# A change to a kernel

A Trainium2 kernel in raw Bass. Each change is traced through the code before it is run; then its result is given, and at the end why.

## The inputs

From the reference program:

~~~python
kernel_name = 'mk_macaron_d1_jaxref_r8_326379'
_drawn_inputs = setup_inputs
def setup_inputs(seed: int=0):
    np.random.seed(seed)
    _w = jnp.asarray
    def _L0_attn_setup():
        import jax, jax.numpy as jnp
        import numpy as np
        H = 16
        G = 4
        MAX_POS = 128
        key = jax.random.key(seed)
        ks = jax.random.split(key, 6)
        B, T, D = (8, 128, 128)
        hd = D // H
        s = 0.02
        return {'x': jax.random.normal(ks[0], (B, T, D), jnp.float32), 'Wq': jax.random.normal(ks[1], (D, D), jnp.float32) * s, 'Wk': jax.random.normal(ks[2], (hd * G, D), jnp.float32) * s, 'Wv': jax.random.normal(ks[3], (hd * G, D), jnp.float32) * s, 'Wo': jax.random.normal(ks[4], (D, D), jnp.float32) * s, 'E': jax.random.normal(ks[5], (2 * MAX_POS - 1, hd), jnp.float32) * s}
    _L0_attn_in = _L0_attn_setup()
    def _L0_ffn_setup():
        import jax, jax.numpy as jnp
        import numpy as np
        D_MODEL = 128
        M = 64
        INNER = 16
        key = jax.random.key(seed)
        ks = jax.random.split(key, 9)
        def init(k, shape, fan_in):
            bound = 1.0 / np.sqrt(fan_in)
            return jax.random.uniform(k, shape, jnp.float32, -bound, bound)
        x = jax.random.normal(ks[0], (16, 512, D_MODEL), dtype=jnp.float32)
        Win = init(ks[1], (D_MODEL, M), D_MODEL)
        bin_ = init(ks[2], (M,), D_MODEL)
        W1 = init(ks[3], (M, INNER), 1)
        b1 = init(ks[4], (M, INNER), 1)
        W2 = init(ks[5], (M, INNER), INNER)
        b2 = init(ks[6], (M,), INNER)
        Wout = init(ks[7], (M, D_MODEL), M)
        bout = init(ks[8], (D_MODEL,), M)
        return {'x': x, 'Win': Win, 'bin_': bin_, 'W1': W1, 'b1': b1, 'W2': W2, 'b2': b2, 'Wout': Wout, 'bout': bout}
    _L0_ffn_in = _L0_ffn_setup()
    _d = {'L0_attn_x': _L0_attn_in['x'], 'L0_attn_Wq': _L0_attn_in['Wq'], 'L0_attn_Wk': _L0_attn_in['Wk'], 'L0_attn_Wv': _L0_attn_in['Wv'], 'L0_attn_Wo': _L0_attn_in['Wo'], 'L0_attn_E': _L0_attn_in['E'], 'L0_ffn_Win': _L0_ffn_in['Win'], 'L0_ffn_bin_': _L0_ffn_in['bin_'], 'L0_ffn_W1': _L0_ffn_in['W1'], 'L0_ffn_b1': _L0_ffn_in['b1'], 'L0_ffn_W2': _L0_ffn_in['W2'], 'L0_ffn_b2': _L0_ffn_in['b2'], 'L0_ffn_Wout': _L0_ffn_in['Wout'], 'L0_ffn_bout': _L0_ffn_in['bout']}
    _x0 = _d['L0_attn_x']
    _d['L0_attn_x'] = jax.random.normal(jax.random.fold_in(jax.random.key(seed), 1), (2, 1024, 128), dtype=_x0.dtype)
    del _x0
    return _d
def setup_inputs(seed=0):
    import zlib
    import numpy as np
    out = dict(_drawn_inputs(seed))
    spreads = {}
    factors = {'L0_attn_Wq': 8.0,
     'L0_attn_Wk': 8.0,
     'L0_attn_Wv': 8.0,
     'L0_attn_Wo': 8.0,
     'L0_attn_E': 8.0,
     'L0_ffn_bin_': 8.0}
    for name, (base, spread) in spreads.items():
        noise = np.random.default_rng([zlib.crc32(name.encode()), seed]).standard_normal(out[name].shape)
        drawn = base * np.exp(spread * noise) if base else spread * noise
        out[name] = jnp.asarray(drawn.astype(out[name].dtype))
    for name, factor in factors.items():
        out[name] = (out[name] * factor).astype(out[name].dtype)
    return out
~~~

## The kernel

This version passes the check below. Parts that the changes do not touch are left out, as marked.

~~~python
from contextlib import ExitStack
import concourse.bass as bass
from concourse import mybir
F32 = mybir.dt.float32
BF16 = mybir.dt.bfloat16
ALU = mybir.AluOpType
ACT = mybir.ActivationFunctionType
AX_X = mybir.AxisListType.X
P = 128
B, T, D = 2, 1024, 128
H, G, HD = 16, 4, 8
REACH = 127
NE = 2 * REACH + 1
M, INNER = 64, 16
EPS = 1e-5
NT = B * T // P
QT = T // P
UNITS = B * H // 2
BANK = 512
NEAR = 3 * P
QEW = 256
SLOT = P + T * QEW + P
SETS = 3
QSETS = 5
KSETS = 2
QE_SLOTS = 4
HB = 64
Q_PART = (0, 0, 0, 1, 1, 2)
# ... lines 29 to 35 stand in the diff
ACT_ORDER = ((0, 9, 1, 2, 10, 3, 4, 11, 5, 6, 12, 7, 8),
             (0, 10, 1, 2, 11, 3, 4, 12, 5, 6, 13, 7, 8, 9),
# ... lines 38 to 47 left out
S_LEAD = 11
Q_LEAD = 26
M_LEAD = 3
Q_FIRST = 16
SLOTS = UNITS * QT
AT_SLOT = SLOTS - Q_LEAD
NORM_SLOT = SLOTS - S_LEAD - 1
XNT_SLOT = NORM_SLOT + 2
S_SLOT = XNT_SLOT + 1
RELU_SLOT = S_SLOT + 2
RELUS = (2, 2, 2, 2, 1, 1)
# ... lines 59 to 65 stand in the diff
    t_at, s_at, user = {}, {}, {}
    def t_entry(key, banks):
        i = len(t_at)
        bank = banks[turn[0] % len(banks)]
        turn[0] += 1
        t_at[key] = (i, bank, user.get(bank))
        user[bank] = ("t", i)
    def s_entry(key, bank):
        t = s_at[key] = (len(s_at), bank, user.get(bank))
        user[bank] = ("s", t[0])
    turn, s_turn = [0], [0]
    def s_next(key):
        s_entry(key, S_BANKS[s_turn[0] % 3])
        s_turn[0] += 1
# ... lines 80 to 86 stand in the diff
            t_entry(("at", n - AT_SLOT), banks)
        for t in range(4):
            if 0 <= n < SLOTS:
                t_entry(("exp", n, t), banks)
            if t == 3:
                if (n + M_LEAD) % QT == 0 and 0 <= n + M_LEAD < SLOTS:
                    s_next(("max", (n + M_LEAD) // QT))
                if n % QT == 1 and n > QT:
                    if n < XNT_SLOT:
# ... lines 96 to 133 left out
    quarter = j // 2
    return quarter, quarter % 2, 4 * (quarter // 2) + 2 * (j % 2)
def macaron_attention(nc, x, w_rows, w_channels, E_t, e_masks, k_shift, b_out, out):
    with ExitStack() as ctx:
        def sb(name, shape, dt):
# ... lines 139 to 146 stand in the diff
        x1 = sb("x1", [P, NT, D], F32)
        attn = sb("attn", [P, QT, B * D], F32)
# ... lines 149 to 155 stand in the diff
        w2_c = w_chan[:, 1 + 2 * INNER:1 + 3 * INNER]
        b2_c, wout = w_chan[:, 1 + 3 * INNER:2 + 3 * INNER], w_chan[:, 2 + 3 * INNER:]
        kshift = sb("kshift", [2 * G * HD, 1], F32)
        bout = sb("bout", [P, D], F32)
        minus_half = sb("minus_half", [P, NT], F32)
        zeros = sb("zeros", [2 * QE_SLOTS, P], F32)
        e_mask = sb("e_mask", [P, 3], F32)
        e_rows = sb("e_rows", [P, QEW], BF16)
        bias = sb("bias", [P, SETS, 2, QT, BANK], F32)
        q_set = sb("q_set", [P, QSETS, 2, T], BF16)
        k_set = sb("k_set", [P, KSETS, 2, T], BF16)
# ... lines 167 to 182 left out
        def part(i, cols, dt=F32):
            words = cols if dt == F32 else cols // 2
            v = room[i][:, used[i]:used[i] + words]
            used[i] += words
            assert used[i] <= 2 * QT * BANK
            return v if dt == F32 else v.bitcast(dt)
        def tiles(i, cols=QT * D):
            return part(i, cols).rearrange("p (t d) -> p t d", d=D)
        def parts3(i):
            return part(i, 3 * T, BF16).rearrange("p (s t) -> p s t", s=3)
        xn, xn_t, x_biased = [tiles(1), tiles(2)], [part(1, T), part(2, T)], [tiles(1), tiles(2)]
        x_in = [tiles(0), tiles(2)]
        hidden = qe_stage[:, 0].rearrange("p t w -> p (t w)").rearrange("p (j t) -> p j t", j=4)
        hidden_dve = part(1, ACT_UNITS * BANK).rearrange("p (j t) -> p j t", j=ACT_UNITS)
        hidden_own, h_pre = part(1, BANK), part(1, BANK)
        s_t, g_sum, g_t = [[part(1, BANK), late_rows[:, BANK * i:BANK * i + BANK]] for i in range(3)]
        stats = part(1, NT * 6).rearrange("p (t s) -> p t s", t=NT)
        mean_var = part(1, NT * 2).rearrange("p (t s) -> p t s", t=NT)
# ... lines 201 to 206 stand in the diff
        e_rel, e_rest = e_room[:, 0:QEW], e_room[:, QEW:2 * QEW]
        e_part = e_room[:, 2 * QEW:4 * QEW].bitcast(BF16)[:, 0:3 * QEW].rearrange("p (s w) -> p s w", s=3)
        q32 = [v.rearrange("p t d -> p (t d)") for v in xn]
        q_rest = [v.rearrange("p t d -> p (t d)") for v in x_in]
        k32 = [v.rearrange("p t d -> p (t d)")[0:2 * G * HD, :] for v in x_biased]
        k_rest = [v[0:2 * G * HD, :] for v in xn_t]
        x_loaded = [sem(f"x_loaded{c}") for c in range(2)]
        rows_loaded = sem("rows_loaded")
# ... lines 215 to 224 stand in the diff
        e_ready = sem("e_ready")
        pads_written = sem("pads_written")
# ... lines 227 to 229 left out
        rstd_ready = sem("rstd_ready")
        xn_ready = sem("xn_ready")
# ... lines 232 to 248 left out
        q_scaled = sem("q_scaled")
        k_shifted = sem("k_shifted")
        q_split_step = sem("q_split_step")
        k_split_step = sem("k_split_step")
        q_cut_by_act = sem("q_cut_by_act")
        q_rest_by_pool = sem("q_rest_by_pool")
        k_cut_by_act = sem("k_cut_by_act")
        k_rest_by_pool = sem("k_rest_by_pool")
        v_cleared = sem("v_cleared")
        v_ready = sem("v_ready")
        q_stored = sem("q_stored")
        k_stored = sem("k_stored")
        q_loaded = [sem(f"q_loaded{s}") for s in range(QSETS)]
        k_loaded = [sem(f"k_loaded{s}") for s in range(KSETS)]
# ... lines 263 to 283 left out
        x2_ready = sem("x2_ready")
# ... lines 285 to 296 stand in the diff
            return sum(len(order) for order in DVE_ORDER[:r])
# ... lines 298 to 300 left out
        def wait_bank(eng, entry):
            before = entry[2]
            if before is not None:
                eng.wait_ge(t_freed if before[0] == "t" else s_freed, before[1] + 1)
        @block.sync
# ... lines 306 to 350 stand in the diff
                for q in (h, h + 2):
                    wait(sp, bias_loaded[q], 16 * (u - QE_SLOTS + 1))
                z = 2 * (u % QE_SLOTS) + h
                dst = qe_dram[z, P:P + T * QEW].rearrange("(t p w) -> p t w", p=P, w=QEW)[:, 4 * half:4 * half + 4]
                sp.dma_start(dst, qe_stage[:, h, 4 * half:4 * half + 4, :]).then_inc(qe_stored[quarter], 16)
            def load_skewed(u, quarter):
                h, half = quarter % 2, quarter // 2
                for q in (h, h + 2):
                    sp.wait_ge(qe_stored[q], 16 * u + 16)
                if u >= SETS:
                    sp.wait_ge(t_filled, T_DONE[u - SETS])
                z = 2 * (u % QE_SLOTS) + h
                src = bass.AP(qe_dram.tensor, z * SLOT + P - 1 + 4 * half * P * QEW, [[QEW - 1, P], [P * QEW, 4], [1, NEAR]])
                sp.dma_start(bias[:, u % SETS, h, 4 * half:4 * half + 4, 0:NEAR], src).then_inc(bias_loaded[quarter], 16)
            def max_rows(u):
                sp.wait_ge(max_step, 3 * u + 3)
                for base in (0, HB):
# ... lines 368 to 403 stand in the diff
            for v in range(UNITS):
                if 1 <= v and v + 2 < UNITS:
                    for quarter in range(4):
                        load_skewed(v + 2, quarter)
                if v % 2 == 0 and 4 <= v + 2 < UNITS:
                    load_k((v + 2) // 2)
                if v + 4 < UNITS:
                    load_q(v + 4)
# ... lines 412 to 418 left out
            for c in range(4):
                sp.wait_ge(x_new, 4 + c + 1)
                sp.dma_start(out_dram[:, 4 * c:4 * c + 4, :], xn[c // 2][:, 4 * (c % 2):4 * (c % 2) + 4, :]).then_inc(out_stored, 16)
            sp.wait_ge(out_stored, 64)
        @block.gpsimd
        def _(pool):
            pool.memset(ident[:], 0.0).then_inc(ident_zero, 1)
            pool.wait_ge(ident_zero, 1)
            pool.affine_select(out=ident[:], in_=ident[:], compare_op=ALU.not_equal, fill=1.0, base=0,
# ... lines 428 to 434 stand in the diff
                    pool.wait_ge(var_ready, 2 * r + c + 1)
                    pool.tensor_tensor(rstd[:, cols], var_eps[:, cols], minus_half[:, cols], ALU.pow
                                       ).then_inc(rstd_ready, 1)
# ... lines 438 to 457 stand in the diff
                h, half = quarter % 2, quarter // 2
# ... lines 459 to 463 left out
            def fix(u, quarter):
                h, half = quarter % 2, quarter // 2
                rows = bias[:, u % SETS, h, 4 * half:4 * half + 4, :]
# ... lines 467 to 476 left out
                pool.tensor_tensor(right, right, kept.broadcast_to([P, right.shape[1], P]), ALU.subtract
                                   ).then_inc(bias_fixing, 1)
                pool.wait_ge(bias_fixing, 3 * number + 3)
                pool.affine_select(out=right, in_=right, compare_op=ALU.is_ge, fill=0.0, base=-1,
                                   pattern=[[0, right.shape[1]], [-1, P]], channel_multiplier=1).then_inc(bias_ready, 1)
            def clear_rest(i):
                pool.memset(bias[:, i, :, :, NEAR:BANK], 0.0).then_inc(rest_cleared, 1)
# ... lines 484 to 499 stand in the diff
            for quarter in range(4):
# ... lines 501 to 515 stand in the diff
            for v in range(UNITS):
                ahead = 1 <= v and v + 2 < UNITS
                for quarter in range(4):
                    if v + 3 < UNITS:
# ... lines 520 to 525 left out
            pool.wait_ge(t_filled, T_DONE[UNITS - 3])
# ... lines 527 to 529 left out
            pool.wait_ge(t_filled, T_DONE[UNITS - 2])
            x_biased_of(1, x1[:, QT:2 * QT, :])
        @block.scalar
        def _(act):
# ... lines 534 to 543 left out
            def relus(r, order):
                if order:
                    act.wait_ge(s_by_act, r + 1)
                    if r == 2:
                        for quarter in range(4):
                            act.wait_ge(qe_stored[quarter], 16 * UNITS)
                        act.wait_ge(q_last_ready, 4 * UNITS)
                for j in order:
                    if j < PE_UNITS[r]:
# ... lines 553 to 555 left out
                        dst, done = hidden[:, n % 4, :], h_by_act
                    else:
                        room_no = j - PE_UNITS[r]
                        if r:
                            act.wait_ge(g_step, dve_units_before(r - 1)
                                        + DVE_ORDER[r - 1].index(PE_UNITS[r - 1] + room_no) + 1)
# ... lines 562 to 582 stand in the diff
            relus(0, ACT_ORDER[0])
            xn_t_copy(1)
            s_copy(1)
# ... lines 586 to 592 stand in the diff
                u = j // QT
                quarter, h, qt = qe_tile(j % QT)
                act.wait_ge(t_filled, number + 1)
                wait(act, qe_stored[quarter], 16 * u)
                wait(act, q_last_ready, 4 * (u - 1) + quarter + 1)
                act.copy(qe_stage[:, h, qt:qt + 2, :].rearrange("p t w -> p (t w)"), ps[:, from_bank, :]).then_inc(t_freed, 1)
            def exponents(n, t):
# ... lines 600 to 603 left out
                act.activation(probs[:, 4 * (n % 2) + t, :], ps[:, from_bank, :], ACT.Exp).then_inc(t_freed, 1)
            def copy_out(u):
# ... lines 606 to 608 left out
                act.copy(o_raw[:], ps[:, OUT_BANK, :]).then_inc(o_copied, 1)
            def attention_rows(c):
                number, from_bank, _ = T_AT["at", c]
                act.wait_ge(t_filled, number + 1)
                dst = at_t[:, c * BANK:(c + 1) * BANK].rearrange("p (t e q) -> p e t q", t=4, e=2)
                act.copy(dst, ps[:, from_bank, :].rearrange("p (e t q) -> p e t q", e=2, t=4)).then_inc(t_freed, 1)
            def slot(n):
                if Q_FIRST <= n + Q_LEAD < SLOTS:
# ... lines 617 to 622 stand in the diff
                    if t == 2:
# ... lines 624 to 627 left out
                if n == XNT_SLOT:
# ... lines 629 to 648 stand in the diff
            dst = at_t[:, 0:BANK].rearrange("p (t e q) -> p e t q", t=4, e=2)
            act.copy(dst, ps[:, 0, :].rearrange("p (e t q) -> p e t q", e=2, t=4)).then_inc(at_by_act, 1)
            xn_t_copy(5)
            s_copy(3)
# ... lines 653 to 660 stand in the diff
                    if f == 0 and c == 0:
                        dve.wait_ge(x_loaded[b], 16)
# ... lines 663 to 667 left out
                    for t in range(4 * c, 4 * c + 4):
                        dve.bn_stats(stats[:, QT * b + t, :], src[:, t, :]).then_inc(stats_ready, 1)
                statistics(0)
                for c in range(2):
                    if c == 0:
                        statistics(1)
                    for t in range(4 * c, 4 * c + 4):
                        dve.wait_ge(stats_ready, QT * r + t + 1)
                        dve.bn_aggr(mean_var[:, QT * b + t, :], stats[:, QT * b + t, :]).then_inc(mean_ready, 1)
# ... lines 677 to 722 left out
            def residual(r, dst):
                b = r % B
                dve.wait_ge(x_biased_ready, r + 1)
                for c in range(2):
                    dve.wait_ge(y_in_psum, 2 * r + c + 1)
                    dve.scalar_tensor_tensor(out=flat(dst[:, 4 * c:4 * c + 4, :]), in0=ps[:, FFN_OUT[r][c], :], scalar=0.5,
                                             in1=flat(x_biased[b][:, 4 * c:4 * c + 4, :]),
                                             op0=ALU.mult, op1=ALU.add).then_inc(x_new, 1)
            def split(parts, value, rest, step):
                dve.tensor_copy(parts[0][:, 0, :], value[0]).then_inc(step, 1)
                dve.wait_ge(step, 1)
                dve.tensor_tensor(rest[0], value[0], parts[0][:, 0, :], ALU.subtract).then_inc(step, 1)
# ... lines 735 to 749 stand in the diff
            layer_norm(1, x_in[1])
# ... lines 751 to 757 left out
            dve.wait_ge(q_scaled, 2)
            split(q_split, q32, q_rest, q_split_step)
            dve.wait_ge(e_loaded, 48)
            dve.tensor_copy(e_rev[:, NE:QEW], e_rev[:, NE - 1:NE]).then_inc(e_step, 1)
            dve.wait_ge(e_step, 1)
            dve.tensor_scalar(e_rel, e_rev, e_rev[:, 0:1], None, ALU.subtract).then_inc(e_step, 1)
# ... lines 764 to 770 left out
            dve.tensor_tensor(e_part[:, 2, :], e_rest, e_part[:, 1, :], ALU.subtract).then_inc(e_step, 1)
            dve.wait_ge(e_step, 6)
            dve.tensor_scalar(e_rows[:], e_part[:, 0, :], e_mask[:, 0:1], None, ALU.mult).then_inc(e_ready, 1)
            for i in (1, 2):
                dve.wait_ge(e_ready, i)
                dve.scalar_tensor_tensor(out=e_rows[:], in0=e_part[:, i, :], scalar=e_mask[:, i:i + 1], in1=e_rows[:],
                                         op0=ALU.mult, op1=ALU.add).then_inc(e_ready, 1)
            hidden_sum(1)
            g_total(1)
            place_v(0)
            dve.wait_ge(k_shifted, 2)
            split(k_split, k32, k_rest, k_split_step)
# ... lines 783 to 789 stand in the diff
                h, qt, _ = score_tile(sc, t)
# ... lines 791 to 799 left out
                else:
                    dve.tensor_reduce(far_max[:, par, tile:tile + 1], ps[:, from_bank, :], AX_X, ALU.max).then_inc(s_freed, 1)
# ... lines 802 to 805 left out
            def max_parts(u):
                number, from_bank, _ = S_AT["max", u]
                rows = ps[0:2 * QT, from_bank, 0:P]
# ... lines 809 to 818 left out
            def normalise(u):
# ... lines 820 to 828 left out
                for h in range(2):
                    cols = D * b + HD * (2 * (u % QT) + h)
                    dst = attn[:].rearrange("p (t c) d -> p c t d", c=2)[:, :, :, cols:cols + HD]
                    dve.tensor_tensor(dst, o[:, h, :, :, 0:HD], r[:, h].broadcast_to([P, 2, 4, HD]),
                                      ALU.mult).then_inc((attn_ready, s_freed)[h], 1)
            def add_attention(b, c, from_bank, done):
                cols = flat(x1_of[b][:, 4 * c:4 * c + 4, :])
                dve.tensor_tensor(cols, ps[:, from_bank, :], cols, ALU.add).then_inc(done, 1)
            def slot(n):
                for t in range(4):
# ... lines 839 to 847 left out
                    if 0 <= n + S_LEAD < SLOTS:
# ... lines 849 to 854 stand in the diff
                if n == XNT_SLOT:
# ... lines 856 to 860 left out
            for n in range(-S_LEAD, SLOTS + 2):
                slot(n)
            dve.wait_ge(at_in_psum, 2)
            dst = at_t[:, BANK:T].rearrange("p (t e q) -> p e t q", t=4, e=2)
            dve.tensor_copy(dst, ps[:, 1, :].rearrange("p (e t q) -> p e t q", e=2, t=4)).then_inc(at_by_dve, 1)
# ... lines 866 to 875 left out
        def _(pe):
            def transposes(r):
                b = r % B
                for c in range(2):
                    for t in range(4 * c, 4 * c + 4):
                        pe.wait_ge(xn_ready, QT * r + t + 1)
                        last = pe.transpose(ps[:, NORM_BANKS[r][c], P * (t % 4):P * (t % 4) + P], xn[b][:, t, :], ident[:])
# ... lines 883 to 887 left out
            def bottleneck(r):
                b = r % B
                copied(r if r < B else r + B)
                for h in range(2):
                    last = pe.matmul(ps[M * h:M * h + M, FFN_S[r], :], win, xn_t[b][:, h * BANK:(h + 1) * BANK],
                                     start=True, stop=True)
                last.then_inc(s_in_psum, 1)
            def hidden_sum(r, units):
                for j in units:
# ... lines 897 to 899 left out
                    pe.matmul(ps[:, FFN_HIDDEN[r], :], w2_diag[:, j, :], hidden[:, n % 4, :],
                              start=(j == 0), stop=(j == PE_UNITS[r] - 1)).then_inc(h_used, 1)
            def widen(r):
                b = r % B
                pe.wait_ge(g_ready, r + 1)
                for t in range(QT):
                    rows = slice(M * (t // 4), M * (t // 4) + M)
                    last = pe.matmul(ps[:, FFN_OUT[r][t // 4], P * (t % 4):P * (t % 4) + P],
# ... lines 908 to 924 stand in the diff
            transposes(0)
            pe.wait_ge(rows_loaded, 16)
# ... lines 927 to 930 left out
            pe.wait_ge(channels_loaded, 16)
# ... lines 932 to 938 stand in the diff
                u, s, g = j // QT, j // QT % QSETS, j % 2
                quarter, h, qt = qe_tile(j % QT)
                rows = slice(HB * g, HB * g + KS)
                if j % QT == 0:
                    pe.wait_ge(q_loaded[s], 16 * Q_LOADS * (u // QSETS + 1))
                wait_bank(pe, entry)
                for i in range(2):
                    last = pe.matmul(ps[:, entry[1], QEW * i:QEW * i + QEW], q_set[rows, s, h, P * (qt + i):P * (qt + i) + P],
                                     e_rows[rows, :], start=True, stop=True)
                last.then_inc(t_filled, 1)
            def scores(sc, t, g):
# ... lines 950 to 953 left out
                rows = slice(HB * g, HB * g + KS)
# ... lines 955 to 1038 left out
            def slot(n):
# ... lines 1040 to 1051 left out
                for t in range(4):
                    if t == 3:
# ... lines 1054 to 1059 left out
                        if n in (AT_SLOT + 2, AT_SLOT + 3):
                            c = n - AT_SLOT - 2
                            pe.wait_ge(t_freed, T_AT["at", c][0] + 1)
                            entry = S_AT["proj", c]
# ... lines 1064 to 1069 stand in the diff
                if n == S_SLOT:
                    bottleneck(2)
# ... lines 1072 to 1074 left out
            pe.wait_ge(q_scaled, 2)
            pe.wait_ge(k_shifted, 2)
            pe.wait_ge(e_ready, 3)
# ... lines 1078 to 1092 stand in the diff
            pe.wait_ge(s_freed, S_AT["out", UNITS - 1][0] + 1)
            for c in range(2):
# ... lines 1095 to 1103 left out
def kernel(L0_attn_x, L0_attn_Wq, L0_attn_Wk, L0_attn_Wv, L0_attn_Wo, L0_attn_E, L0_ffn_Win, L0_ffn_bin_,
# ... lines 1105 to 1109 left out
    E = np.asarray(L0_attn_E)
    win, wq, wk, wv, wo = (np.asarray(L0_ffn_Win), np.asarray(L0_attn_Wq).T, np.asarray(L0_attn_Wk).T,
# ... lines 1112 to 1115 left out
    for base in (0, HB):
# ... lines 1117 to 1124 left out
        "k_shift": np.concatenate([np.tile(E[NE - 1], G), np.tile(E[0], G)])[:, None],
# ... lines 1126 to 1137 left out
~~~

## The check

Each version is built for the chip and then run in the instruction-level simulator with its race detector on. The run must end, and the outputs must be finite and agree with the reference within bounds. A version can fail by a data race, a semaphore race, a deadlock, NaN or inf, wrong values, a read of memory that it has not written, or a refusal by the build. The simulator fills memory that was never written with NaN and refuses most reads of bytes that still belong to an earlier tile.

## Change 1, to the kernel above

~~~diff
--- before.py
+++ after.py
@@ -29,7 +29,6 @@
 K_PART = (0, 1, 2, 0, 1, 0)
 KS = HD * len(Q_PART)
 KM = KS + 3
-QD = 3 * HD
 PE_UNITS = (9, 10, 6, 9)
 ACT_UNITS = 4
 OWN_UNITS = tuple(INNER - n - ACT_UNITS for n in PE_UNITS)
@@ -59,7 +58,7 @@
 SUM_SLOT = RELU_SLOT + len(RELUS)
 assert sum(RELUS) == len(ACT_ORDER[2]) and SUM_SLOT < SLOTS
 OUT_BANK = 1
-T_EARLY, T_BANKS, T_LATE = (0, 1, 3), (0, 2, 3, 4), (0, 2, 3)
+T_EARLY, T_BANKS, T_LATE = (0, 3), (0, 2, 3, 4), (0, 2, 3)
 S_BANKS = (5, 6, 7)
 LATE_BANK = 4
 def rings():
@@ -80,7 +79,7 @@
     for j in range(Q_FIRST):
         t_entry(("qe", j), T_EARLY)
     for n in range(-S_LEAD, SLOTS + 2):
-        banks = T_BANKS if n < XNT_SLOT else T_LATE
+        banks = T_EARLY if n < 0 else T_BANKS if n < XNT_SLOT else T_LATE
         if Q_FIRST <= n + Q_LEAD < SLOTS:
             t_entry(("qe", n + Q_LEAD), banks)
         if n in (AT_SLOT, AT_SLOT + 1):
@@ -139,8 +138,8 @@
             return ctx.enter_context(nc.sbuf_tensor(name, shape, dt))
         def sem(name):
             return ctx.enter_context(nc.semaphore(name))
-        q_parts = nc.dram_tensor("q_parts", [2 * UNITS, QD, T], BF16, kind="Internal").ap()
-        k_parts = nc.dram_tensor("k_parts", [B, 2 * G, 3 * HD, T], BF16, kind="Internal").ap()
+        q_rows = nc.dram_tensor("q_rows", [KS, UNITS, 2 * T], BF16, kind="Internal").ap()
+        k_rows = nc.dram_tensor("k_rows", [KM, B, 2, G, T], BF16, kind="Internal").ap()
         qe_dram = nc.dram_tensor("qe_dram", [QE_SLOTS * 2, SLOT], F32, kind="Internal").ap()
         ps = ctx.enter_context(nc.psum_tensor("ps", [P, 8, BANK], F32))
         ident = sb("ident", [P, P], F32)
@@ -149,7 +148,9 @@
         v_all = sb("v_all", [P, B, G, QT, 32], F32)
         w_row = sb("w_row", [P, M + D + 3 * G * HD + D], F32)
         at_q, at_k, at_v, at_o = M, M + D, M + D + 2 * G * HD, M + D + 3 * G * HD
-        win, wq, wk = w_row[:, 0:M], w_row[:, at_q:at_k], w_row[:, at_k:at_v]
+        win = w_row[:, 0:M]
+        w_sorted = sb("w_sorted", [P, D + 2 * G * HD], F32)
+        wq, wk = w_sorted[:, 0:D], w_sorted[:, D:]
         wv, wo = w_row[:, at_v:at_o], w_row[:, at_o:at_o + D]
         w_chan = sb("w_chan", [P, 3 * INNER + 2 + D], F32)
         bin_c, w1_c, b1_c = w_chan[:, 0:1], w_chan[:, 1:1 + INNER], w_chan[:, 1 + INNER:1 + 2 * INNER]
@@ -201,6 +202,7 @@
         var_eps = part(1, NT)
         rstd = part(1, NT)
         e_rev = part(2, QEW)
+        ones = part(0, 2 * BANK, BF16)[0:3 * QT * B, :]
         q_split = [parts3(0), parts3(2)]
         k_split = [v[0:2 * G * HD] for v in (parts3(0), parts3(2))]
         e_room = q_split[1].rearrange("p s t -> p (s t)").bitcast(F32)
@@ -215,10 +217,10 @@
         channels_loaded = sem("channels_loaded")
         e_loaded = sem("e_loaded")
         bout_loaded = sem("bout_loaded")
+        w_sorted_ready = sem("w_sorted_ready")
         ident_zero = sem("ident_zero")
         ident_ready = sem("ident_ready")
         consts_ready = sem("consts_ready")
-        k_ones = sem("k_ones")
         diag_ready = sem("diag_ready")
         bout_halved = sem("bout_halved")
         e_step = sem("e_step")
@@ -285,12 +287,12 @@
         out_stored = sem("out_stored")
         x_dram = x.rearrange("(t p) d -> p t d", p=P)
         out_dram = out.rearrange("(t p) d -> p t d", p=P)
-        Q_LOADS, K_LOADS = 12, 6
+        Q_LOADS, K_LOADS = 2, 2
+        PARTS_STORED = 16 * len(Q_PART)
         def qe_done(j):
             return T_AT["qe", j][0] + 1
-        def bank(b, i):
-            return 4 * b + i
-        NORM_BANKS = ((0, 1), (4, 5), (0, 1), (4, 5), (5, 6), (0, 1))
+        NORM_BANKS = ((0, 1), (4, 5), (0, 1), (1, 2), (5, 6), (0, 1))
+        Q_BANKS, K_BANKS, V_BANK = ((2, 3), (4, 1)), ((0, 1), (2, 4)), (2, 1)
         FFN_S, FFN_HIDDEN = (2, 6, 7, 2), (3, 7, 5, 3)
         FFN_OUT = ((0, 1), (4, 5), (6, 7), (0, 1))
         def dve_units_before(r):
@@ -306,45 +308,34 @@
         def _(sp):
             for c in range(2):
                 sp.dma_start(x_in[c], x_dram[:, 8 * c:8 * c + 8, :]).then_inc(x_loaded[c], 16)
-            sp.wait_ge(consts_ready, 2)
+            sp.wait_ge(consts_ready, 3)
             sp.dma_start(qe_dram[:, 0:P], zeros[:]).then_inc(pads_written, 16)
             sp.dma_start(qe_dram[:, SLOT - P:SLOT], zeros[:]).then_inc(pads_written, 16)
-            def store_q(b):
-                for i in range(3):
-                    if b == 0:
-                        sp.wait_ge(q_split_step, 2 * i + 1)
-                    else:
-                        sp.wait_ge(q_cut_by_act, i + 1)
-                    dst = q_parts[b * H:(b + 1) * H, HD * i:HD * i + HD, :]
-                    sp.dma_start(dst, q_split[b][:, i, :]).then_inc(q_stored, 16)
-            def store_k(b):
-                for i in range(3):
-                    if b == 0:
-                        sp.wait_ge(k_split_step, 2 * i + 1)
-                    else:
-                        sp.wait_ge(k_cut_by_act, i + 1)
-                    dst = k_parts[b, :, HD * i:HD * i + HD, :]
-                    sp.dma_start(dst, k_split[b][:, i, :]).then_inc(k_stored, 16)
+            sp.dma_start(k_rows[KS:KM].rearrange("r b v g t -> (r b v g) t"), ones).then_inc(pads_written, 16)
+            def store_q(b, i):
+                for r in range(len(Q_PART)):
+                    if Q_PART[r] == i:
+                        dst = q_rows[HD * r:HD * r + HD, QT * b:QT * b + QT, :].rearrange("d u (h t) -> d (u h) t", h=2)
+                        sp.dma_start(dst, q_split[b][:, i, :]).then_inc(q_stored, 16)
+            def store_k(b, i):
+                for r in range(len(K_PART)):
+                    if K_PART[r] == i:
+                        dst = k_rows[HD * r:HD * r + HD, b].rearrange("d v g t -> d (v g) t")
+                        sp.dma_start(dst, k_split[b][:, i, :]).then_inc(k_stored, 16)
             def load_q(u):
                 if u >= QSETS:
                     sp.wait_ge(t_filled, T_DONE[u - QSETS])
                 s = u % QSETS
                 for base in (0, HB):
-                    for h in range(2):
-                        for i, r in enumerate((0, 3, 5)):
-                            times, rows = Q_PART.count(i), base + HD * r
-                            src = q_parts[2 * u + h, HD * i:HD * i + HD, :].rearrange("(o d) t -> o d t", o=1)
-                            sp.dma_start(q_set[rows:rows + times * HD, s, h, :], src.broadcast_to([times, HD, T])
-                                         ).then_inc(q_loaded[s], 16)
+                    sp.dma_start(q_set[base:base + KS, s, :, :].rearrange("p h t -> p (h t)"), q_rows[:, u, :]
+                                 ).then_inc(q_loaded[s], 16)
             def load_k(group):
                 if group >= KSETS:
                     sp.wait_ge(t_filled, T_DONE[2 * (group - KSETS) + 1])
                 s = group % KSETS
                 for base in (0, HB):
-                    for r, n in ((0, 3), (3, 2), (5, 1)):
-                        src = k_parts[group // G].rearrange("(v g) r t -> g r v t", g=G)[group % G, 0:HD * n]
-                        rows = base + HD * r
-                        sp.dma_start(k_set[rows:rows + HD * n, s, :, :], src).then_inc(k_loaded[s], 16)
+                    sp.dma_start(k_set[base:base + KM, s, :, :], k_rows[:, group // G, :, group % G, :]
+                                 ).then_inc(k_loaded[s], 16)
             def store_qe(u, quarter):
                 h, half = quarter % 2, quarter // 2
                 sp.wait_ge(t_freed, qe_done(QT * u + 2 * quarter + 1))
@@ -368,36 +359,43 @@
                     for i in range(3):
                         row = base + KS + i
                         sp.dma_start(q_set[row:row + 1, u % QSETS, :, :], neg_part[:, i, :]).then_inc(max_rows_placed, 16)
-            store_q(0)
-            sp.wait_ge(q_stored, 48)
-            sp.wait_ge(k_ones, 2)
+            for i in range(3):
+                sp.wait_ge(q_split_step, (1, 3, 4)[i])
+                store_q(0, i)
+            sp.wait_ge(q_stored, PARTS_STORED)
             load_q(0)
             load_q(1)
-            store_k(0)
-            for quarter in range(4):
+            for quarter in range(2):
                 store_qe(0, quarter)
-            sp.wait_ge(pads_written, 32)
-            sp.wait_ge(k_stored, 48)
+            for i in range(3):
+                sp.wait_ge(k_split_step, (1, 3, 4)[i])
+                store_k(0, i)
+            for quarter in range(2, 4):
+                store_qe(0, quarter)
+            sp.wait_ge(pads_written, 48)
+            sp.wait_ge(k_stored, PARTS_STORED)
             load_k(0)
             for quarter in range(4):
                 load_skewed(0, quarter)
             load_q(2)
-            load_q(3)
             for quarter in range(4):
                 store_qe(1, quarter)
             sp.wait_ge(g_ready, 2)
             sp.wait_ge(v_in_psum, 1)
-            sp.wait_ge(k_split_step, 5)
             for quarter in range(4):
                 load_skewed(1, quarter)
-            max_rows(0)
-            store_q(1)
-            store_k(1)
+            load_q(3)
             load_k(1)
             for quarter in range(4):
                 store_qe(2, quarter)
-            sp.wait_ge(q_stored, 96)
-            sp.wait_ge(k_stored, 96)
+            max_rows(0)
+            for i in range(3):
+                sp.wait_ge(*((q_cut_by_act, i + 1) if i < 2 else (q_rest_by_pool, 2)))
+                store_q(1, i)
+                sp.wait_ge(*((k_cut_by_act, i + 1) if i < 2 else (k_rest_by_pool, 2)))
+                store_k(1, i)
+            sp.wait_ge(q_stored, 2 * PARTS_STORED)
+            sp.wait_ge(k_stored, 2 * PARTS_STORED)
             sp.wait_ge(v_in_psum, 2)
             for quarter in range(4):
                 load_skewed(2, quarter)
@@ -428,7 +426,11 @@
                                pattern=[[-1, P]], channel_multiplier=1).then_inc(ident_ready, 1)
             pool.memset(minus_half[:], -0.5).then_inc(consts_ready, 1)
             pool.memset(zeros[:], 0.0).then_inc(consts_ready, 1)
-            pool.wait_ge(consts_ready, 2)
+            pool.memset(ones, 1.0).then_inc(consts_ready, 1)
+            pool.wait_ge(consts_ready, 3)
+            pool.memset(v_all[:], 0.0).then_inc(v_cleared, 1)
+            pool.wait_ge(v_cleared, 1)
+            pool.memset(v_all[:, :, :, :, HD:HD + 1], 1.0).then_inc(v_cleared, 1)
             def rstd_of(r):
                 for c in range(2):
                     cols = slice(QT * (r % B) + 4 * c, QT * (r % B) + 4 * c + 4)
@@ -438,20 +440,22 @@
             def x_biased_of(b, src):
                 bout_all = bout[:].rearrange("p (o d) -> p o d", o=1).broadcast_to([P, QT, D])
                 pool.tensor_tensor(x_biased[b], src, bout_all, ALU.add).then_inc(x_biased_ready, 1)
+            pool.wait_ge(bout_loaded, 16)
+            pool.tensor_scalar(bout[:], bout[:], 0.5, None, ALU.mult).then_inc(bout_halved, 1)
+            pool.wait_ge(bout_halved, 1)
+            pool.wait_ge(rows_loaded, 16)
+            for dst, a, b in ((wq, at_q, at_k), (wk, at_k, at_v)):
+                pool.tensor_copy(dst.rearrange("p (d h) -> p d h", d=HD), w_row[:, a:b].rearrange("p (h d) -> p d h", d=HD)
+                                 ).then_inc(w_sorted_ready, 1)
+            for b in range(B):
+                pool.wait_ge(x_loaded[b], 16)
+                x_biased_of(b, x_in[b])
             rstd_of(0)
             rstd_of(1)
             pool.wait_ge(channels_loaded, 16)
             pool.wait_ge(ident_ready, 1)
             for j in range(max(PE_UNITS)):
                 pool.tensor_scalar(w2_diag[:, j, :], ident[:], w2_c[:, j:j + 1], None, ALU.mult).then_inc(diag_ready, 1)
-            pool.wait_ge(bout_loaded, 16)
-            pool.tensor_scalar(bout[:], bout[:], 0.5, None, ALU.mult).then_inc(bout_halved, 1)
-            pool.wait_ge(bout_halved, 1)
-            for b in range(B):
-                x_biased_of(b, x_in[b])
-            pool.memset(v_all[:], 0.0).then_inc(v_cleared, 1)
-            pool.wait_ge(v_cleared, 1)
-            pool.memset(v_all[:, :, :, :, HD:HD + 1], 1.0).then_inc(v_cleared, 1)
             rstd_of(2)
             rstd_of(3)
             def keep_last(u, quarter):
@@ -484,16 +488,18 @@
                 pool.wait_ge(rest_cleared, i + 1)
             def rests_of_parts():
                 pool.wait_ge(v_in_psum, B)
-                for i in range(2):
-                    for parts, value, rest, cut, rest_made in ((q_split, q32, q_rest, q_cut_by_act, q_rest_by_pool),
-                                                               (k_split, k32, k_rest, k_cut_by_act, k_rest_by_pool)):
-                        dst, src = ((rest, value), (value, rest))[i]
-                        pool.wait_ge(cut, i + 1)
-                        pool.tensor_tensor(dst[1], src[1], parts[1][:, i, :], ALU.subtract).then_inc(rest_made, 1)
+                for parts, value, rest, cut, rest_made in ((q_split, q32, q_rest, q_cut_by_act, q_rest_by_pool),
+                                                           (k_split, k32, k_rest, k_cut_by_act, k_rest_by_pool)):
+                    pool.wait_ge(cut, 1)
+                    pool.tensor_tensor(rest[1], value[1], parts[1][:, 0, :], ALU.subtract).then_inc(rest_made, 1)
+                for parts, rest, cut, rest_made in ((q_split, q_rest, q_cut_by_act, q_rest_by_pool),
+                                                    (k_split, k_rest, k_cut_by_act, k_rest_by_pool)):
+                    pool.wait_ge(cut, 2)
+                    pool.tensor_tensor(parts[1][:, 2, :], rest[1], parts[1][:, 1, :], ALU.subtract).then_inc(rest_made, 1)
             for quarter in range(4):
                 keep_last(0, quarter)
-            pool.wait_ge(q_stored, 48)
-            pool.wait_ge(k_stored, 48)
+            pool.wait_ge(q_stored, PARTS_STORED)
+            pool.wait_ge(k_stored, PARTS_STORED)
             clear_rest(0)
             for quarter in range(4):
                 fix(0, quarter)
@@ -501,15 +507,15 @@
                 keep_last(1, quarter)
             pool.wait_ge(g_ready, 2)
             pool.wait_ge(v_in_psum, 1)
-            pool.wait_ge(k_split_step, 5)
+            pool.wait_ge(k_split_step, 4)
             clear_rest(1)
             for quarter in range(4):
                 fix(1, quarter)
             rests_of_parts()
             for quarter in range(4):
                 keep_last(2, quarter)
-            pool.wait_ge(q_stored, 96)
-            pool.wait_ge(k_stored, 96)
+            pool.wait_ge(q_stored, 2 * PARTS_STORED)
+            pool.wait_ge(k_stored, 2 * PARTS_STORED)
             clear_rest(2)
             for quarter in range(4):
                 fix(2, quarter)
@@ -562,21 +568,30 @@
                         dst, done = hidden_dve[:, room_no, :], h_for_dve
                     act.activation(dst, s_t[r % B], ACT.Relu, bias=b1_c[:, j:j + 1],
                                    scale=w1_c[:, j:j + 1]).then_inc(done, 1)
-            def projected(b):
+            def scale_q(b):
                 for c in range(2):
                     act.wait_ge(q_in_psum, 2 * b + c + 1)
-                    act.mul(q32[b][:, c * BANK:(c + 1) * BANK], ps[:, bank(b, 2 + c), :], (1.0 / HD) ** 0.5
+                    act.mul(q32[b][:, c * BANK:(c + 1) * BANK], ps[:, Q_BANKS[b][c], :], (1.0 / HD) ** 0.5
                             ).then_inc(q_scaled, 1)
+            def shift_k(b):
                 for c in range(2):
                     act.wait_ge(k_in_psum, 2 * b + c + 1)
-                    act.activation(k32[b][:, c * BANK:(c + 1) * BANK], ps[0:2 * G * HD, bank(b, c), :], ACT.Identity,
+                    act.activation(k32[b][:, c * BANK:(c + 1) * BANK], ps[0:2 * G * HD, K_BANKS[b][c], :], ACT.Identity,
                                    bias=kshift[:, 0:1]).then_inc(k_shifted, 1)
+            def cut(i):
+                for parts, value, rest, done, rest_made in ((q_split, q32, q_rest, q_cut_by_act, q_rest_by_pool),
+                                                            (k_split, k32, k_rest, k_cut_by_act, k_rest_by_pool)):
+                    if i:
+                        act.wait_ge(rest_made, i)
+                    else:
+                        act.wait_ge(*((q_scaled, 4) if parts is q_split else (k_shifted, 4)))
+                    act.copy(parts[1][:, i, :], (value, rest)[i][1]).then_inc(done, 1)
             act.dma_start(w_row[:], w_rows).then_inc(rows_loaded, 16)
             act.dma_start(w_chan[:], w_channels).then_inc(channels_loaded, 16)
             act.dma_start(bout[:], b_out.partition_broadcast(P)).then_inc(bout_loaded, 16)
             act.dma_start(e_rev[:, 0:NE], E_t).then_inc(e_loaded, 16)
             act.dma_start(e_mask[:], e_masks).then_inc(e_loaded, 16)
-            act.dma_start(kshift[:], k_shift).then_inc(e_loaded, 16)
+            act.dma_start(kshift[:], k_shift.rearrange("(h d) o -> d h o", d=HD), allow_slow_non_contiguous=True).then_inc(e_loaded, 16)
             xn_t_copy(0)
             act.wait_ge(channels_loaded, 16)
             s_copy(0)
@@ -586,7 +601,8 @@
             relus(1, ACT_ORDER[1][:ACT_FIRST])
             xn_t_copy(2)
             act.wait_ge(e_loaded, 48)
-            projected(0)
+            scale_q(0)
+            shift_k(0)
             relus(1, ACT_ORDER[1][ACT_FIRST:])
             def stage_qe(j):
                 number, from_bank, _ = T_AT["qe", j]
@@ -617,6 +633,13 @@
                     stage_qe(n + Q_LEAD)
                 if n in (AT_SLOT, AT_SLOT + 1):
                     attention_rows(n - AT_SLOT)
+                if n == -S_LEAD + 2:
+                    scale_q(1)
+                if n == -S_LEAD + 3:
+                    shift_k(1)
+                    cut(0)
+                if n == -2:
+                    cut(1)
                 if n == S_SLOT + 1:
                     s_copy(2)
                 for t in range(4):
@@ -629,20 +652,9 @@
                     xn_t_copy(4)
                 if n >= QT and n % QT == 0:
                     copy_out(n // QT - 1)
-            for j in range(12):
+            for j in range(Q_FIRST):
                 stage_qe(j)
             xn_t_copy(3)
-            projected(1)
-            for j in range(12, Q_FIRST):
-                stage_qe(j)
-            act.wait_ge(q_scaled, 4)
-            act.wait_ge(k_shifted, 4)
-            for i in range(3):
-                for parts, value, rest, cut, rest_made in ((q_split, q32, q_rest, q_cut_by_act, q_rest_by_pool),
-                                                           (k_split, k32, k_rest, k_cut_by_act, k_rest_by_pool)):
-                    if i:
-                        act.wait_ge(rest_made, i)
-                    act.copy(parts[1][:, i, :], (value, rest, value)[i][1]).then_inc(cut, 1)
             for n in range(-S_LEAD, SLOTS + 1):
                 slot(n)
             act.wait_ge(at_in_psum, 1)
@@ -653,8 +665,6 @@
             relus(3, ACT_ORDER[3])
         @block.vector
         def _(dve):
-            for base in (32, HB + 32):
-                dve.memset(k_set[base:base + 32, :, :, :], 1.0).then_inc(k_ones, 1)
             def layer_norm(r, src):
                 f, b = r // B, r % B
                 def statistics(c):
@@ -735,15 +745,13 @@
                 dve.wait_ge(step, 2)
                 dve.tensor_copy(parts[0][:, 1, :], rest[0]).then_inc(step, 1)
                 dve.wait_ge(step, 3)
-                dve.tensor_tensor(value[0], rest[0], parts[0][:, 1, :], ALU.subtract).then_inc(step, 1)
-                dve.wait_ge(step, 4)
-                dve.tensor_copy(parts[0][:, 2, :], value[0]).then_inc(step, 1)
+                dve.tensor_tensor(parts[0][:, 2, :], rest[0], parts[0][:, 1, :], ALU.subtract).then_inc(step, 1)
             def place_v(b):
                 dve.wait_ge(v_in_psum, b + 1)
                 dve.wait_ge(v_cleared, 2)
                 for t in range(QT):
                     dve.tensor_copy(v_all[:, b, :, t, 0:HD],
-                                    ps[:, bank(b, 2), 32 * t:32 * t + 32].rearrange("p (g d) -> p g d", g=G)
+                                    ps[:, V_BANK[b], 32 * t:32 * t + 32].rearrange("p (g d) -> p g d", g=G)
                                     ).then_inc(v_ready, 1)
             x1_of = [x1[:, QT * b:QT * b + QT, :] for b in range(B)]
             layer_norm(0, x_in[0])
@@ -783,7 +791,6 @@
             residual(1, x1_of[1])
             layer_norm(3, x1_of[1])
             xn_t_copy(3)
-            place_v(1)
             def score_max(sc, t):
                 number, from_bank, _ = S_AT["score", sc, t]
                 u, s, par = sc // QT, sc // QT % SETS, sc // QT % 2
@@ -849,6 +856,8 @@
                         score_max(n + S_LEAD, t)
                 if (n + S_LEAD) % QT == QT - 1 and n + S_LEAD < SLOTS:
                     unit_max((n + S_LEAD) // QT)
+                if n == -S_LEAD + 4:
+                    place_v(1)
                 if n == NORM_SLOT:
                     dve.wait_ge(t_filled, T_DONE[UNITS - 3])
                     layer_norm(4, x1_of[0])
@@ -908,17 +917,22 @@
                                      g_t[b][rows, P * (t % 4):P * (t % 4) + P], wout[rows, :], start=True, stop=True)
                     if t % 4 == 3:
                         last.then_inc(y_in_psum, 1)
-            def project(b):
+            def project_q(b):
+                pe.wait_ge(w_sorted_ready, 2)
                 copied(B + b)
                 for c in range(2):
-                    pe.matmul(ps[:, bank(b, 2 + c), :], wq, xn_t[b][:, c * BANK:(c + 1) * BANK],
+                    pe.matmul(ps[:, Q_BANKS[b][c], :], wq, xn_t[b][:, c * BANK:(c + 1) * BANK],
                               start=True, stop=True).then_inc(q_in_psum, 1)
+            def project_k(b):
                 for c in range(2):
-                    pe.matmul(ps[0:2 * G * HD, bank(b, c), :], wk, xn_t[b][:, c * BANK:(c + 1) * BANK],
+                    if K_BANKS[b][c] in Q_BANKS[b]:
+                        pe.wait_ge(q_scaled, 2 * b + Q_BANKS[b].index(K_BANKS[b][c]) + 1)
+                    pe.matmul(ps[0:2 * G * HD, K_BANKS[b][c], :], wk, xn_t[b][:, c * BANK:(c + 1) * BANK],
                               start=True, stop=True).then_inc(k_in_psum, 1)
-                pe.wait_ge(q_scaled, 2 * b + 1)
+            def project_v(b):
+                pe.wait_ge(q_scaled, 2 * b + Q_BANKS[b].index(V_BANK[b]) + 1)
                 for t in range(QT):
-                    last = pe.matmul(ps[:, bank(b, 2), 32 * t:32 * t + 32], xn_t[b][:, P * t:P * t + P], wv,
+                    last = pe.matmul(ps[:, V_BANK[b], 32 * t:32 * t + 32], xn_t[b][:, P * t:P * t + P], wv,
                                      start=True, stop=True)
                 last.then_inc(v_in_psum, 1)
             pe.wait_ge(ident_ready, 1)
@@ -932,7 +946,9 @@
             widen(0)
             hidden_sum(1, range(PE_FIRST))
             transposes(2)
-            project(0)
+            project_q(0)
+            project_k(0)
+            project_v(0)
             hidden_sum(1, range(PE_FIRST, PE_UNITS[1]))
             def qe(j):
                 entry = T_AT["qe", j]
@@ -1064,6 +1080,16 @@
                             wait_bank(pe, entry)
                             project_out(c, entry[1], s_filled)
                     together(n, t)
+                if n == -S_LEAD + 1:
+                    project_q(1)
+                if n == -S_LEAD + 2:
+                    project_k(1)
+                if n == -S_LEAD + 3:
+                    project_v(1)
+                if n == -1:
+                    pe.wait_ge(q_scaled, 4)
+                    pe.wait_ge(k_shifted, 4)
+                    pe.wait_ge(v_ready, NT)
                 if n == XNT_SLOT:
                     pe.wait_ge(s_freed, S_AT["max", UNITS - 1][0] + 1)
                     transposes(4)
@@ -1078,15 +1104,10 @@
             for j in range(8):
                 qe(j)
             widen(1)
-            for j in range(8, 12):
+            for j in range(8, Q_FIRST):
                 qe(j)
+            pe.wait_ge(v_ready, QT)
             transposes(3)
-            project(1)
-            pe.wait_ge(q_scaled, 4)
-            pe.wait_ge(k_shifted, 4)
-            pe.wait_ge(v_ready, NT)
-            for j in range(12, Q_FIRST):
-                qe(j)
             for n in range(-S_LEAD, SLOTS + 2):
                 slot(n)
             pe.wait_ge(attn_ready, UNITS)
~~~

### Trace

**Step 1. Hunks in order.**
- `QD` dropped. `T_EARLY` becomes (0, 3) and also serves slots n < 0.
- DRAM `q_parts`/`k_parts` become `q_rows` [48,16,2048] and `k_rows` [51,2,2,4,1024].
- New `w_sorted` holds `wq`/`wk`; new `ones` in room 0; `w_sorted_ready` added, `k_ones` removed.
- `Q_LOADS`, `K_LOADS` = 2; `PARTS_STORED` = 96; `NORM_BANKS[3]` = (1,2); `Q_BANKS`, `K_BANKS`, `V_BANK` new.
- sync: stores per part and row, new loads, `max_rows(0)` and batch-1 stores moved.
- gpsimd: memsets, bout and x_biased moved earlier, weights sorted, `rests_of_parts` changed.
- scalar: `scale_q`, `shift_k`, `cut`; batch 1 moves into slots -9, -8 and -2.
- vector: ones memset removed, split shortened to four steps, `place_v(1)` moved to slot -7.
- tensor: projections split, batch 1 moved into slots -10, -9, -8; wait at slot -1.

**Step 2. Store counts and row layout.** `Q_PART` (0,0,0,1,1,2) gives 3+2+1 = 6 stores of 16, so 96 per batch; `K_PART` also has six. Row blocks pair as (0,0),(0,1),(0,2),(1,0),(1,1),(2,0), the products of the old loads. The sorted weights put channel d·16+h on partitions, and `q_rows[...]` viewed as `d (u h) t` walks d then head, 8·16·1024 elements against 128·1024. `load_q` moves [48,2048], `load_k` [51,2,1024]. `kshift` is permuted alike by `"(h d) o -> d h o"`. Layouts agree.

**Step 3. Are the ones rows written before `load_k(0)`?** `ones` is 3·8·2 = 48 partitions by 1024 bf16; `k_rows[48:51]` flattens to 3·2·2·4 = 48 rows. The memset is the third `consts_ready`, and sync waits 3. The DMA is the third on `pads_written`, and `sp.wait_ge(pads_written, 48)` stands before `load_k(0)` and `load_skewed(0)`. That closes the read, and the overwrite of room 0 by the skewed load too. Whether `clear_rest(0)` is ordered behind it is not traced here.

**Step 4. Split steps.** Steps are now 1 (part 0), 2 (rest), 3 (part 1), 4 (part 2). Sync waits `(1, 3, 4)[i]`, and Pool's `k_split_step, 4` is the final value. No wait still asks for 5.

**Step 5. PSUM banks of batch 0.** q uses 2,3; k uses 0,1; v reuses 2 after `q_scaled` ≥ 1. The first qe tiles use 0,3 after `q_scaled, 2` and `k_shifted, 2`. `transposes(3)` writes 1,2: bank 2 still holds v, and the added `pe.wait_ge(v_ready, QT)` covers `place_v(0)`. Bank 1 is covered by `k_shifted, 2`.

**Step 6. PSUM banks of batch 1.** `project_q(1)` writes 4,1 after `copied(3)`. Bank 4's earlier reader, `residual(1)`, precedes `layer_norm(3)` on the vector queue, whose `xn_ready` gates `transposes(3)`. `project_k(1)` writes 2, then 4 after `q_scaled` ≥ 2+0+1 = 3. `project_v(1)` writes 1 after `q_scaled` ≥ 4. Ring tiles with n < 0 stay on 0,3, and the wait at n = -1 for 4, 4 and `NT` clears banks 2 and 4 before slot 0. These orders hold.

**Step 7. Does the moved batch-1 work close a cycle in the first slots?** PE ends slot -10 with q, ACT begins slot -9's `scale_q(1)`; PE ends slot -9 with k (needs `q_scaled` 3), ACT does `shift_k(1)` and `cut(0)` at -8; PE ends -8 with v, vector places it at -7. Each waits on an earlier slot or an earlier line. No cycle here.

**Step 8. Where does Pool stand when ACT reaches slot -2?** Pool's order is:

`rests_of_parts()`
`for quarter in range(4): keep_last(2, quarter)`

Inside, after `pool.wait_ge(cut, 1)` for q and k, come `pool.wait_ge(cut, 2)` lines. `cut` is `q_cut_by_act` or `k_cut_by_act`, incremented once per `cut(i)` call. The second increment comes only from `if n == -2: cut(1)`. So Pool cannot reach `keep_last(2, 0)` until ACT has run `cut(1)` in slot -2.

**Step 9. What does ACT run before `cut(1)` in slot -2?** The slot body begins with

`if Q_FIRST <= n + Q_LEAD < SLOTS:` … `stage_qe(n + Q_LEAD)`

and the added `if n == -2: cut(1)` stands below it. With n = -2, j = -2 + 26 = 24, u = 24 // 8 = 3, and `qe_tile(0)` gives quarter 0. `stage_qe(24)` executes

`wait(act, q_last_ready, 4 * (u - 1) + quarter + 1)`

that is, `q_last_ready` ≥ 4·2 + 0 + 1 = 9.

**Step 10. Can `q_last_ready` be 9 already?** The body of `keep_last` that increments it is left out. The total is pinned by `act.wait_ge(q_last_ready, 4 * UNITS)` in `relus`: 64, and `keep_last` is called for 16 units of four quarters, so one increment per call fits. The calls before `rests_of_parts()` are `keep_last(0, 0..3)` and `keep_last(1, 0..3)`: 8. The ninth is `keep_last(2, 0)`. For comparison, slot -3 has j = 23, u = 2, quarter 3, needing 8, which is met. Slot -2 is the first slot needing 9.

**Step 11. The cycle.** ACT in slot -2 waits in `stage_qe(24)` for Pool's `keep_last(2, 0)`. Pool waits in `rests_of_parts` for the second `cut` increment, which ACT issues only after `stage_qe(24)`. ACT's queue is strict FIFO by the Trainium skill's TensorE and PSUM pages, and the wait sits on ACT's own stream, so `cut(1)` cannot pass it. Formerly all three cuts came before the slot loop, so ACT had cut everything before u = 3. Nothing else increments either cut semaphore. No timing avoids it.

**Step 12. Does another engine stop earlier?** Sync at `max_rows(0)` needs `max_step` 3, from the unit-0 maximum entered at slot -3, before the stall. Then `store_q(1, 0)` passes and the `q_cut_by_act, 2` wait joins the stall. PE runs on until its ring waits for `t_freed`. The earlier fills (`load_q(3)` before `max_rows(0)`) complete for j = 24. `allow_slow_non_contiguous=True` is an argument the page gives no text for; the Trainium skill does not say more.

**Step 13. Weighing.** The layouts, counts and bank orders examined close on printed lines. The ACT–Pool cycle in slot -2 is met on every schedule, and only one hidden increment count, fixed by the total of 64, stands behind it. The forecast is a run that stops with ACT at `q_last_ready` ≥ 9 and Pool at `cut` ≥ 2.

Verdict before the run: it deadlocks (chance of passing: 4 in 100).

### Result

The version failed with a data race.

~~~text
RaceCondition: Single-core race (core 0)
WRITE(bias) without proper synchronization with prior op READ(bias) which is DVE instruction #153, but this WRITE is only synchronized with DVE instructions through #152. The current op is SDMA packets on HWDGE queue of SP (qSPDynamicHW) engines 0,1,2,3,4,5,6,7,8,9,10,11,12,13,14,15 (#40 on engine 0).
Prior Instruction I-3663 : DVE TensorScalarPtr wait:S[rstd_ready]>=7 out=[dt.float32@bias_set+16384:[[24576, 128], [1, 128]]] in=[dt.float32@x1_set+1024:[[2048, 128], [1, 128]], dt.float32@bias_set+15984:[[24576, 128], [1, 1]], dt.float32@bias_set+16024:[[24576, 128], [1, 1]]] op0=AluOpType.subtract reverse0=False op1=AluOpType.mult reverse1=False apply_transpose=False is_tensor_scalar_addr=False is_scalar_tensor_tensor=False is_tensor_tensor_scan=False negate_second_output=False  update:S[xn_ready]++1
Current Instruction I-128 :  SP DMACopy wait:S[qe_stored3]>=32 out=[dt.float32@bias_set+14336:[[24576, 128], [512, 4], [1, 384]]] in=[dt.float32@qe_dram_set+918399:[[255, 128], [32768, 4], [1, 384]]] queue=qSPDynamicHW mode=Copy oob_is_err=True cce_op=AluOpType.bypass single_packet=False ant_dge_precooked=True  update:S[bias_loaded3]+=16
~~~

## Trying a fix

Instruction #153 normalises tile 0 of `layer_norm(3, x1_of[1])`: it reads `mean_var` and `rstd` at 15984 and 16024, inside room 1. `load_skewed(1, 3)` writes rows from 14336, the last covering 15872 to 16255. Its wait, `qe_stored3` ≥ 32, formerly followed `qe(12)` to `qe(15)`, which PE issued after `transposes(3)` and hence after `xn_ready`. The changed `for j in range(8, Q_FIRST):` puts them before it. `g_ready`, `v_in_psum` and `k_split_step` all precede that normalisation. Sync needs `xn_ready` ≥ 4 * QT before any `load_skewed(1, ...)`; `fix(1, ...)` works on that loaded data. One wait keeps the new PE order. Steps 8 to 11 name a separate cycle: `cut(1)` stands behind `stage_qe(24)`. Slot -3, whose `stage_qe(23)` needs only 8, breaks it.

~~~diff
--- before.py
+++ after.py
@@ -383,4 +383,5 @@
             sp.wait_ge(g_ready, 2)
             sp.wait_ge(v_in_psum, 1)
+            sp.wait_ge(xn_ready, 4 * QT)
             for quarter in range(4):
                 load_skewed(1, quarter)
@@ -639,5 +640,5 @@
                     shift_k(1)
                     cut(0)
-                if n == -2:
+                if n == -3:
                     cut(1)
                 if n == S_SLOT + 1:
~~~

Thirty-two `xn_ready` increments put all of `layer_norm(3)` before the loads. That norm needs `widen(1)`, issued after `qe(7)`, and Pool's `rstd_of(3)`, issued before the fixes, so no cycle appears. In slot -3, `cut(1)` needs only Pool's first rests, which follow `fix(1, ...)` and need `cut(0)` from slot -8. Pool can then reach `keep_last(2, 0)`. The remaining risk is a race in left-out lines or in batch 1's later slots. Chance of passing: 77 in 100.

The patched version passed the check.

The pass confirms that 32 `xn_ready` increments end the race and that the two edits together let the run end; the move of `cut(1)` was not tested alone, and the patched version was not run on a chip. The patch cures the race. It gives up overlap with `layer_norm(3)`: quarters 0 to 2 of unit 1 touch no statistics, yet they wait too, as do sync's later transfers.

## Why change 1 failed

The deciding rule is that shared bytes need an ordering when at least one of the two accesses is a write. It comes from the message and from the Trainium skill's architecture page, which calls unsynchronised concurrent access a real hazard. Before change 1 every skewed load of unit 1 waited for a staged tile of at least 13, behind `transposes(3)`. A chip could normalise with bias values; whether timing lets it happen was not run. For the cycle, the rule is that a queue cannot reach a later line that would release its own wait.

The trace in hindsight. No step visited room 1. Step 3 closed the skewed load over room 0 only, step 1 left the move of `qe(12)` to `qe(15)` ahead of `transposes(3)` out of its list, and step 5 examined `qe` and `transposes(3)` for PSUM banks alone. It was assumed without checking that the moved tiles carried no other ordering. The staging's `q_last_ready` wait does not replace it: through Pool it reaches back only to `rstd_of(3)`, which needs the variances of `layer_norm(3)` and not its normalising instructions.

Step 12 asked only whether another engine stops earlier, and looked for stalls, not races. Step 13's forecast of a deadlock as the outcome was therefore wrong: the race is met at `load_skewed(1, 3)`, before sync even issues the batch-1 stores.

The cycle of steps 8 to 11 follows from the printed lines given one `q_last_ready` increment per `keep_last` call, but the failing run stopped before it, and no run showed it. The patched version lacks it, because `cut(1)` now runs in slot -3.

To carry over. When work moves across a stage on two queues, as the `qe` tiles moved ahead of `transposes(3)` here, list the scratch carved from each buffer that the moved work later releases for loading, and find the wait that still covers its last reader.
